# A change to a kernel

A Trainium2 kernel in Tile for eight cores. Each change is traced through the code before it is run; then its result is given, and at the end why.

## The inputs

From the reference program:

~~~python
kernel_name = 'mk_adj_resnorm_d2_adj_r2_f175dc'
_drawn_inputs = setup_float32
def setup_float32(seed: int=0):
    np.random.seed(seed)
    _w = jnp.asarray
    def _rec_inputs():
        import jax
        import jax.numpy as jnp
        _gk = jax.random.key(0)
        x = 7.22e-05 + 1 * jax.random.normal(jax.random.fold_in(_gk, 1), (4096, 256), jnp.float32)
        _w = (1.0 + jnp.arange(4096, dtype=jnp.float32)) ** (-0.5)
        _w = _w / _w.mean()
        _pij = jnp.clip(0.00195312 * _w[:, None] * _w[None, :], 0.0, 1.0)
        _a = jax.random.uniform(jax.random.fold_in(_gk, 2), (4096, 4096)) < _pij
        _a = jnp.logical_or(_a, jnp.eye(4096, dtype=bool))
        _af = _a.astype(jnp.float32)
        _af = _af * jax.random.uniform(jax.random.fold_in(_gk, 3), (4096, 4096), jnp.float32, 0.05, 1)
        adj = _af
        return (x, adj)
    x, adj = _rec_inputs()
    def _L0_gnn_setup():
        import jax, jax.numpy as jnp
        import numpy as np
        N, NFEAT, NHID = (8192, 256, 256)
        def _gc_layer(x, adj, W):
            support = adj @ x
            h = jnp.concatenate([x, support], axis=1)
            return h @ W
        key = jax.random.key(0)
        k1, k2, k3, k4 = jax.random.split(key, 4)
        x = jax.random.normal(k1, (N, NFEAT), dtype=jnp.float32)
        adj = jax.random.uniform(k2, (N, N), dtype=jnp.float32)
        stdv1 = 1.0 / np.sqrt(NHID)
        W1 = jax.random.uniform(k3, (2 * NFEAT, NHID), dtype=jnp.float32, minval=-stdv1, maxval=stdv1)
        W2 = jax.random.uniform(k4, (2 * NHID, NHID), dtype=jnp.float32, minval=-stdv1, maxval=stdv1)
        return {'x': x, 'adj': adj, 'W1': W1, 'W2': W2}
    _L0_gnn_all = _L0_gnn_setup()
    _L0_gnn_in = {k: v for k, v in _L0_gnn_all.items() if k in ('W1', 'W2')}
    del _L0_gnn_all
    def _L1_gnn_setup():
        import jax, jax.numpy as jnp
        import numpy as np
        N = 4096
        D_IN = 256
        D_OUT = 256
        EDGE_P = 0.004
        def _xavier_uniform(key, fan_in, fan_out):
            bound = np.sqrt(6.0 / (fan_in + fan_out))
            return jax.random.uniform(key, (fan_in, fan_out), jnp.float32, -bound, bound)
        key = jax.random.key(0)
        kx, ks, kw, ku = jax.random.split(key, 4)
        x = jax.random.normal(kx, (N, D_IN), dtype=jnp.float32)
        S = (jax.random.uniform(ks, (N, N), dtype=jnp.float32) < EDGE_P).astype(jnp.float32)
        W = _xavier_uniform(kw, D_IN, D_OUT)
        U = _xavier_uniform(ku, D_OUT, D_OUT)
        return {'x': x, 'S': S, 'W': W, 'U': U}
    _L1_gnn_all = _L1_gnn_setup()
    _L1_gnn_in = {k: v for k, v in _L1_gnn_all.items() if k in ('W', 'U')}
    del _L1_gnn_all
    return {'x': x, 'adj': adj, 'L0_gnn_W1': _L0_gnn_in['W1'], 'L0_gnn_W2': _L0_gnn_in['W2'], 'L1_gnn_W': _L1_gnn_in['W'], 'L1_gnn_U': _L1_gnn_in['U']}
def setup_float32(seed=0):
    import zlib
    import numpy as np
    out = dict(_drawn_inputs(seed))
    spreads = {}
    factors = {}
    for name, (base, spread) in spreads.items():
        noise = np.random.default_rng([zlib.crc32(name.encode()), seed]).standard_normal(out[name].shape)
        drawn = base * np.exp(spread * noise) if base else spread * noise
        out[name] = jnp.asarray(drawn.astype(out[name].dtype))
    for name, factor in factors.items():
        out[name] = (out[name] * factor).astype(out[name].dtype)
    return out
def setup_inputs():
    return {k: jnp.asarray(v).astype(jnp.bfloat16) for k, v in setup_float32(0).items()}
~~~

## The kernel

This version passes the check below.

~~~python
import contextlib
import concourse.bass as bass
import concourse.tile as tile
from concourse import mybir
from concourse.libnrt import PhysicalAddress, get_dma_mask_from_physical, logical_to_physical_core_id
from concourse.masks import make_identity
BF = mybir.dt.bfloat16
F32 = mybir.dt.float32
ALU = mybir.AluOpType
ACTF = mybir.ActivationFunctionType
ENG = mybir.EngineType
NEG = -1.0e30
EPS = 1e-5
GROUPS = [list(range(8))]
def input_shard_spec():
    return {"adj": (("core_a", "core_b", "hbm"), None)}
def kernel(tc, ins, outs):
    nc = tc.nc
    x, adj, out = ins["x"], ins["adj"], outs[0]
    pid_sp = nc.sync.partition_id()
    pid_dve = nc.vector.partition_id()
    pid_pool = nc.gpsimd.partition_id()
    with contextlib.ExitStack() as st:
        const = st.enter_context(tc.tile_pool(name="const", bufs=1))
        big = st.enter_context(tc.tile_pool(name="big", bufs=1))
        work = st.enter_context(tc.tile_pool(name="work", bufs=2))
        small = st.enter_context(tc.tile_pool(name="small", bufs=4))
        pa = st.enter_context(tc.tile_pool(name="pa", bufs=1, space=bass.MemoryType.PSUM))
        po = st.enter_context(tc.tile_pool(name="po", bufs=2, space=bass.MemoryType.PSUM))
        tps = []
        def tp_tile(shape, dtype, name):
            tps.append(name)
            return pa.tile(shape, dtype, name="%s%d" % (name, len(tps)), offset=8192 + len(tps) % 2 * 2048)
        ident = const.tile([128, 128], BF, name="ident")
        make_identity(nc, ident[:])
        eps = const.tile([128, 2], F32, name="eps")
        nc.vector.memset(eps[:], EPS)
        mone = const.tile([128, 2], F32, name="mone")
        nc.vector.memset(mone[:], -1.0)
        mhalf = const.tile([128, 2], F32, name="mhalf")
        nc.vector.memset(mhalf[:], -0.5)
        A = [[big.tile([128, 2, 1024], BF, name="A%d%d" % (h, c), tag="abuf", bufs=8) for c in range(4)] for h in range(2)]
        Ad = const.tile([128, 4, 128], BF, name="Ad")
        X = big.tile([128, 32, 256], BF, name="X", tag="xx")
        AT = big.tile([128, 32, 512], BF, name="AT")
        MB = [big.tile([128, 4096], BF, name="MB%d" % t, tag="mb%d" % t) for t in range(4)]
        H1p = [big.tile([128, 2, 8, 256], BF, name="H1%d" % h, tag="h1%d" % h) for h in range(2)]
        H1 = [H1p[s // 2][:, s % 2] for s in range(4)]
        X1p = big.tile([128, 4, 8, 2, 128], BF, name="X1T", tag="xx")
        X1T = [X1p[:, c] for c in range(4)]
        HR = [big.tile([128, 2, 8, 256], BF, name="HR%d" % h, tag="hr%d" % h) for h in range(2)]
        xl = const.tile([128, 4, 256], BF, name="xl")
        W1 = const.tile([128, 4, 256], BF, name="W1")
        W2 = const.tile([128, 4, 256], BF, name="W2")
        Wt = const.tile([128, 2, 256], BF, name="Wt")
        Ut = const.tile([128, 2, 256], BF, name="Ut")
        UT = const.tile([128, 2, 256], BF, name="UT")
        WT = const.tile([128, 2, 256], BF, name="WT")
        V = const.tile([128, 2, 256], BF, name="V")
        Am = const.tile([128, 2, 256], BF, name="Am")
        y1 = const.tile([128, 4, 256], F32, name="y1")
        x1b = const.tile([128, 4, 256], BF, name="x1b")
        ob = const.tile([128, 4, 256], BF, name="ob")
        hl = const.tile([128, 4, 256], BF, name="hl", tag="hl")
        xlT = const.tile([128, 2, 512], BF, name="xlT")
        hlT = const.tile([128, 2, 512], BF, name="hlT")
        x1T = const.tile([128, 4, 2, 128], BF, name="x1T")
        qT = const.tile([128, 4, 2, 128], BF, name="qT")
        def load_a(h, c0, c1):
            return nc.sync.dma_start(out=A[h][c0 // 1024][:, :, c0 % 1024:(c1 - 1) % 1024 + 1],
                                     in_=adj[h * 256:(h + 1) * 256, c0:c1].rearrange("(t p) c -> p t c", p=128))
        def load_at(h, c0, c1):
            nc.sync.dma_start_transpose(out=AT[:, c0 // 128:c1 // 128, h * 256:(h + 1) * 256],
                                        in_=adj[h * 256:(h + 1) * 256, c0:c1])
        def after(inst, *others):
            for o in others:
                tc.add_manual_dep(inst.ins, o.ins.name, mybir.DependencyInfo(
                    mybir.DependencyClass.Sync, mybir.DependencyReason.DATA), reason="dma order")
        def load_x(c0, c1):
            nc.sync.dma_start(out=X[:, c0 // 128:c1 // 128, :],
                              in_=x[c0:c1, :].rearrange("(k p) f -> p k f", p=128))
        def load_w(dst, name):
            return nc.sync.dma_start(out=dst[:], in_=ins[name].rearrange("(k p) f -> p k f", p=128))
        with tc.manual_schedule(engines={ENG.SP}):
            load_w(Ut, "L1_gnn_U")
            load_w(Wt, "L1_gnn_W")
            for c in range(5):
                load_a(0, c * 512, c * 512 + 512)
                load_x(c * 512, c * 512 + 512)
            for h, c in ((1, 0), (0, 5), (1, 1), (0, 6), (1, 2), (1, 3), (1, 4), (0, 7), (1, 5), (1, 6), (1, 7)):
                load_at(h, c * 512, c * 512 + 512)
                if h == 0:
                    load_x(c * 512, c * 512 + 512)
            load_w(W1, "L0_gnn_W1")
            for t in range(4):
                nc.sync.dma_start(out=Ad[:, t, :], in_=adj[t * 128:(t + 1) * 128, bass.ds(pid_sp * 512 + t * 128, 128)])
        def gc_rows(t, selfT, supT, W):
            p = po.tile([128, 256], F32, name="hrow", tag="o")
            for f in range(2):
                nc.tensor.matmul(p[:], selfT[:, f, t * 128:(t + 1) * 128], W[:, f, :], start=(f == 0), stop=False)
            for f in range(2):
                nc.tensor.matmul(p[:], supT[f], W[:, 2 + f, :], start=False, stop=(f == 1))
            return p
        def transpose_rows(src, dst, t0, nt):
            tp = tp_tile([128, 2, nt, 128], BF, "tpr")
            for f in range(2):
                for t in range(nt):
                    nc.tensor.transpose(tp[:, f, t, :], src[:, t0 + t, f * 128:(f + 1) * 128], ident[:])
            nc.vector.tensor_copy(out=dst[:, :, t0 * 128:(t0 + nt) * 128].rearrange("p f (t i) -> p f t i", t=nt), in_=tp[:])
        def ln_stats(*srcs):
            mv = small.tile([128, 2], F32, name="mv")
            stats = (small.tile([128, 1, 6], F32, name="stats") if len(srcs) == 1 else
                     work.tile([128, 256], F32, name="stats2", tag="y", bufs=2)[:, 0:12].rearrange("p (k s) -> p k s", k=2))
            ve = small.tile([128, 1], F32, name="ve")
            rstd = small.tile([128, 1], F32, name="rstd")
            for k, src in enumerate(srcs):
                nc.vector.bn_stats(out=stats[:, k, :], in_=src)
            nc.vector.bn_aggr(out=mv[:], in_=stats[:, :, :].rearrange("p k s -> p (k s)"))
            return mv, ve, rstd
        def ln_rstd(on_act, mv, ve, rstd, bias=None):
            if on_act:
                nc.scalar.activation(ve[:], mv[:, 1:2], ACTF.Sqrt, bias=eps[:, 0:1] if bias is None else bias)
                nc.vector.reciprocal(out=rstd[:], in_=ve[:])
            else:
                nc.vector.tensor_scalar(out=ve[:], in0=mv[:, 1:2], scalar1=EPS, scalar2=None, op0=ALU.add)
                nc.gpsimd.tensor_tensor(out=rstd[:], in0=ve[:], in1=mhalf[:, 0:1], op=ALU.pow)
            return mv, rstd
        def act_table(func):
            warm = small.tile([128, 1], F32, name="warm")
            nc.scalar.activation(warm[:], eps[:, 1:2], func)
        def ln_apply(dst, src, mv, rstd):
            nc.vector.tensor_scalar(out=dst, in0=src, scalar1=mv[:, 0:1], scalar2=rstd[:],
                                    op0=ALU.subtract, op1=ALU.mult)
        with tc.manual_schedule(engines={ENG.PE, ENG.DVE, ENG.Activation, ENG.Pool}):
            acc2 = {}
            def layer2(s, t):
                if s == 0:
                    acc2[t] = pa.tile([128, 512], F32, name="acc2_%d" % t, offset=t * 2048)
                for r in range(8):
                    for f in range(2):
                        nc.tensor.matmul(acc2[t][:, f * 128:(f + 1) * 128], H1[s][:, r, f * 128:(f + 1) * 128],
                                         AT[:, r * 4 + s, t * 128:(t + 1) * 128],
                                         start=(s == 0 and r == 0 and f == 0), stop=(s == 3 and r == 7), skip_group_check=True)
            def evac(on_act, dst, src):
                if on_act:
                    nc.scalar.copy(out=dst, in_=src)
                else:
                    nc.vector.tensor_copy(out=dst, in_=src)
            def wtr(src, dst, on_act):
                tp = tp_tile([128, 2, 2, 128], BF, "tpw")
                for a in range(2):
                    for b in range(2):
                        nc.tensor.transpose(tp[:, b, a, :], src[:, a, b * 128:(b + 1) * 128], ident[:])
                evac(on_act, dst[:].rearrange("p b (a i) -> p b a i", a=2), tp[:])
            def wprep(lT, rr, dst):
                for a in range(2):
                    p = po.tile([128, 256], F32, name="wp", tag="o")
                    for b in range(2):
                        nc.tensor.matmul(p[:], lT[:, b, a * 128:(a + 1) * 128], rr[:, b, :], start=(b == 0), stop=(b == 1))
                    evac(a, dst[:, a, :], p[:])
            with tc.collective(replica_groups=GROUPS, shared_outs=[h_[:] for h_ in H1p], sems=4) as cc:
                acc1 = {}
                def tr1(h, g):
                    tp = tp_tile([128, 4, 2, 128], BF, "tpa")
                    for kk in range(4):
                        for t in range(2):
                            nc.tensor.transpose(tp[:, kk, t, :], A[h][g // 2][:, t, (g % 2 * 4 + kk) * 128:(g % 2 * 4 + kk + 1) * 128], ident[:])
                    dst = AT[:, g * 4:g * 4 + 4, h * 256:(h + 1) * 256]
                    src = tp[:].rearrange("p k t i -> p k (t i)")
                    nc.vector.tensor_copy(out=dst[:, 0:2], in_=src[:, 0:2])
                    nc.scalar.copy(out=dst[:, 2:4], in_=src[:, 2:4])
                def mm1(h, g):
                    if g == 0:
                        acc1[h] = [pa.tile([128, 256], F32, name="acc1_%d%d" % (h, f), offset=(2 * h + f) * 2048) for f in range(2)]
                    ks = range(g * 4, g * 4 + 4)
                    for k, f in [(k, f) for f in range(2) for k in ks] if (h, g) == (1, 7) else [(k, f) for k in ks for f in range(2)]:
                        nc.tensor.matmul(acc1[h][f][:], X[:, k, f * 128:(f + 1) * 128],
                                         AT[:, k, h * 256:(h + 1) * 256], start=(k == 0), stop=(k == 31))
                def evac1(h):
                    s = work.tile([128, 2, 256], BF, name="supT", tag="supT")
                    nc.vector.tensor_copy(out=s[:, 0, :], in_=acc1[h][0][:])
                    nc.scalar.copy(out=s[:, 1, :], in_=acc1[h][1][:])
                    return s
                def rows1(h, s):
                    for tt in range(2):
                        t = 2 * h + tt
                        p = gc_rows(t, xlT, [s[:, f, tt * 128:(tt + 1) * 128] for f in range(2)], W1)
                        if tt == 0:
                            nc.vector.tensor_scalar(out=hl[:, t, :], in0=p[:], scalar1=0.0, scalar2=None, op0=ALU.max)
                        else:
                            nc.scalar.activation(hl[:, t, :], p[:], ACTF.Relu)
                        inc = cc.remote_dma_broadcast_einops(H1[t], hl[:, t, :], remote_sem=cc.sems[t],
                                                             repeat="R p f -> S p R f")
                        cc.wait_inc(cc.sems[t], inc, acquire=[H1[t]])
                nc.vector.memset(qT[:], 0.0)
                wu = po.tile([128, 512], F32, name="wu", tag="o")
                for i in range(4):
                    nc.tensor.matmul(wu[:], qT[:, 0, 0, :], qT[:, 0:2].rearrange("p t f i -> p (t f i)"), start=True, stop=True)
                wtr(Ut, UT, False)
                wtr(Wt, WT, True)
                tr1(0, 0)
                wprep(UT, WT, V)
                tr1(0, 1)
                mm1(0, 0)
                wprep(WT, V, Am)
                for g in range(1, 5):
                    if g < 4:
                        tr1(0, g + 1)
                    mm1(0, g)
                for h, g in ((1, 0), (0, 5), (1, 1), (0, 6), (1, 2), (1, 3), (1, 4)):
                    mm1(h, g)
                nc.vector.tensor_copy(out=xl[:], in_=X[:, bass.ds(pid_dve * 4, 4), :])
                mm1(0, 7)
                s0 = evac1(0)
                transpose_rows(xl, xlT, 0, 4)
                for g in range(5, 7):
                    mm1(1, g)
                rows1(0, s0)
                last_x1 = cc.last_trigger
                mm1(1, 7)
                s1 = evac1(1)
                transpose_rows(hl, hlT, 0, 2)
                rows1(1, s1)
                layer2(0, 0)
            with tc.manual_schedule(engines={ENG.SP}):
                after(load_a(0, 2560, 3072), last_x1)
                load_a(0, 3072, 4096)
                load_a(1, 0, 1024)
                load_a(1, 1024, 2048)
                load_w(W2, "L0_gnn_W2")
                load_a(1, 2048, 3072)
                load_a(1, 3072, 4096)
            def mask(t):
                for c in range(4):
                    mask_piece(t, c)
                mask_diag(t)
            def mask_piece(t, c):
                nc.vector.tensor_scalar(out=MB[t][:, c * 1024:(c + 1) * 1024], in0=A[t // 2][c][:, t % 2, :],
                                        scalar1=0.0, scalar2=NEG, op0=ALU.is_le, op1=ALU.mult)
            def mask_diag(t):
                tmp = work.tile([128, 128], F32, name="dtmp", tag="y", bufs=2)
                nc.vector.tensor_tensor(out=tmp[:], in0=Ad[:, t, :], in1=ident[:], op=ALU.add)
                nc.vector.tensor_scalar(out=MB[t][:, bass.ds(pid_dve * 512 + t * 128, 128)], in0=tmp[:],
                                        scalar1=0.0, scalar2=NEG, op0=ALU.is_le, op1=ALU.mult)
            sup2 = {}
            def evac2(t):
                sup2[t] = work.tile([128, 2, 128], BF, name="sup2", tag="sup2")
                nc.scalar.copy(out=sup2[t][:], in_=acc2[t][:, 0:256].rearrange("p (f i) -> p f i", f=2))
            lnp = {}
            def rows2(t):
                p = gc_rows(t, hlT, [sup2[t][:, f, :] for f in range(2)], W2)
                nc.vector.scalar_tensor_tensor(out=y1[:, t, :], in0=p[:], scalar=0.0, in1=xl[:, t, :],
                                               op0=ALU.max, op1=ALU.add)
                st_ = ln_stats(y1[:, t, :])
                lnp[t] = lambda: ln_rstd(t == 3, *st_)
                if t < 3:
                    lnp[t] = lnp[t]()
            def apply2(t):
                ln_apply(x1b[:, t, :], y1[:, t, :], *lnp[t])
            hr = const.tile([128, 4, 256], BF, name="hr", tag="hl")
            def q_hr(t):
                p = tp_tile([128, 2, 128], F32, "qp")
                for g in range(2):
                    for f in range(2):
                        nc.tensor.matmul(p[:, g, :], Am[:, f, g * 128:(g + 1) * 128], x1T[:, t, f, :],
                                         start=(f == 0), stop=(f == 1))
                nc.scalar.copy(out=qT[:, t], in_=p[:])
                p = po.tile([128, 256], F32, name="hrp", tag="o")
                for f in range(2):
                    nc.tensor.matmul(p[:], x1T[:, t, f, :], Wt[:, f, :], start=(f == 0), stop=(f == 1))
                nc.scalar.copy(out=hr[:, t, :], in_=p[:])
            for t in range(1, 4):
                layer2(0, t)
            mask(0)
            transpose_rows(hl, hlT, 2, 2)
            mask(1)
            layer2(1, 0)
            layer2(1, 1)
            layer2(1, 2)
            layer2(1, 3)
            for c in range(2):
                mask_piece(2, c)
                mask_piece(3, c)
            ms, mx, sp = {}, {}, {}
            def scores(t, c, parts=(0, 1)):
                if 0 not in parts:
                    return score_mm(t, c, parts)
                if c == 0:
                    mx[t] = small.tile([128, 4], F32, name="mx")
                ms[t, c] = big.tile([128, 8, 128], F32, name="ms", tag="abuf", bufs=8)
                sp[t, c] = pa.tile([128, 8, 128], F32, name="scp%d%d" % (t, c), offset=((0, 1, 0)[len(sp)] if len(sp) < 3 else (2, 1, 0)[len(sp) % 3]) * 4096)
                score_mm(t, c, parts)
            def score_mm(t, c, parts):
                for rr in parts:
                    rs = slice(rr * 4, rr * 4 + 4)
                    for f in range(2):
                        nc.tensor.matmul(sp[t, c][:, rs, :], qT[:, t, f, :], X1T[c][:, rs, f, :], start=(f == 0), stop=(f == 1))
            def ttr(t, c):
                mbv = MB[t][:].rearrange("p (r c i) -> p r c i", r=8, c=4)
                nc.vector.tensor_tensor_reduce(
                    out=ms[t, c][:], in0=sp[t, c][:], in1=mbv[:, :, c, :], scale=1.0, scalar=-3.0e38,
                    op0=ALU.add, op1=ALU.max, accum_out=mx[t][:, c:c + 1])
            with tc.collective(replica_groups=GROUPS, shared_outs=[X1p[:], HR[0][:], HR[1][:]], sems=8) as cc:
                def x1_send(t):
                    tp = tp_tile([128, 2, 128], BF, "tpx")
                    for f in range(2):
                        nc.tensor.transpose(tp[:, f, :], x1b[:, t, f * 128:(f + 1) * 128], ident[:])
                    nc.scalar.copy(out=x1T[:, t], in_=tp[:])
                    inc = cc.remote_dma_broadcast_einops(X1T[t], x1T[:, t], remote_sem=cc.sems[t],
                                                         repeat="R p f i -> S p R f i")
                    cc.wait_inc(cc.sems[t], inc, acquire=[X1T[t]])
                def hr_send(t):
                    inc = cc.remote_dma_broadcast_einops(HR[t // 2][:, t % 2], hr[:, t, :], remote_sem=cc.sems[4 + t],
                                                         repeat="R p f -> S p R f")
                    cc.wait_inc(cc.sems[4 + t], inc, acquire=[HR[t // 2][:, t % 2]])
                act_table(ACTF.Sqrt)
                layer2(2, 0)
                layer2(3, 0)
                evac2(0)
                layer2(2, 1)
                rows2(0)
                mask_piece(2, 2)
                mask_piece(3, 2)
                apply2(0)
                layer2(3, 1)
                evac2(1)
                layer2(2, 2)
                rows2(1)
                mask_piece(2, 3)
                mask_piece(3, 3)
                apply2(1)
                x1_send(0)
                layer2(3, 2)
                evac2(2)
                layer2(2, 3)
                rows2(2)
                mask_diag(2)
                x1_send(1)
                q_hr(0)
                hr_send(0)
                apply2(2)
                mask_diag(3)
                layer2(3, 3)
                evac2(3)
                q_hr(1)
                rows2(3)
                x1_send(2)
                lnp[3] = lnp[3]()
                scores(0, 0)
                apply2(3)
                ttr(0, 0)
                q_hr(2)
                scores(0, 1, (0,))
                x1_send(3)
                scores(0, 1, (1,))
                ttr(0, 1)
                q_hr(3)
                act_table(ACTF.Exp)
                hr_send(1)
                hr_send(2)
                hr_send(3)
                for t, c in ((1, 0), (0, 2)):
                    scores(t, c)
                    ttr(t, c)
            es, ls = {}, {}
            PTs = {}
            PTb = [big.tile([128, 4, 8, 128], BF, name="PTb%d" % h, tag="h1%d" % h) for h in range(2)]
            def pt_slot(t, c):
                i = (t * 4 + c) % 13
                if i < 5:
                    PTs[t, c] = work.tile([128, 8, 128], BF, name="PT", tag="PT", bufs=5)[:]
                else:
                    PTs[t, c] = PTb[(i - 5) // 4][:, (i - 5) % 4]
            def softmax(t):
                nm = small.tile([128, 1], F32, name="nm")
                nc.vector.tensor_reduce(out=nm[:], in_=mx[t][:], axis=mybir.AxisListType.X, op=ALU.max, negate=True)
                l = small.tile([128, 4], F32, name="l")
                for c in range(4):
                    e = es[t, c] = work.tile([128, 1024], BF, name="e", tag="e", bufs=8)
                    nc.scalar.activation(e[:], ms[t, c][:].rearrange("p r i -> p (r i)"), ACTF.Exp,
                                         bias=nm[:], accum_out=l[:, c:c + 1])
                    pt_slot(t, c)
                    nc.sync.dma_start_transpose(out=PTs[t, c], in_=e[:])
                ls[t] = l
            pool_tr = {(0, 1), (0, 2), (0, 3), (1, 2), (2, 1)}
            def mult(eng, t, c):
                blk = AT[:].rearrange("p (r c) i -> p c r i", c=4)[:, c, :, t * 128:(t + 1) * 128]
                eng.tensor_tensor(out=PTs[t, c], in0=PTs[t, c], in1=blk, op=ALU.mult)
            def tr(t, c):
                if (t, c) not in pool_tr:
                    mult(nc.vector, t, c)
            ot = {}
            rls = {}
            x1l = UT[:, 0, :]
            epl = const.tile([128, 1], F32, name="epl")
            def recip(t):
                l2 = small.tile([128, 2], F32, name="l2")
                ll = small.tile([128, 1], F32, name="ll")
                rls[t] = small.tile([128, 1], F32, name="rl")
                nc.gpsimd.tensor_tensor(out=l2[:], in0=ls[t][:, 0:2], in1=ls[t][:, 2:4], op=ALU.add)
                nc.gpsimd.tensor_tensor(out=ll[:], in0=l2[:, 0:1], in1=l2[:, 1:2], op=ALU.add)
                if t < 3:
                    nc.gpsimd.tensor_tensor(out=rls[t][:], in0=ll[:], in1=mone[:, 0:1], op=ALU.pow)
                else:
                    rls[t] = ll
            def scale_last():
                nc.vector.tensor_scalar(out=x1l, in0=x1b[:, 3, :], scalar1=rls[3][:], scalar2=None, op0=ALU.mult)
                nc.vector.tensor_scalar(out=epl[:], in0=rls[3][:], scalar1=rls[3][:], scalar2=EPS, op0=ALU.mult, op1=ALU.mult)
            def post(t):
                y = work.tile([128, 256], F32, name="y", tag="y", bufs=2)
                nc.vector.scalar_tensor_tensor(out=y[:], in0=ot[t][:], scalar=rls[t][:], in1=x1b[:, t, :], op0=ALU.mult, op1=ALU.add)
                return y, ln_rstd(False, *ln_stats(y[:]))
            def post2(t, y, st_):
                ln_apply(ob[:, t, :], y[:], *st_)
            CUT = [(0, 192), (192, 256)]
            fin = contextlib.ExitStack()
            OB, OBp = [], []
            def alloc_out():
                for t in range(2):
                    o_ = big.tile([128, 2, 8, 256], BF, name="OB%d" % t, tag="mb%d" % t)
                    OBp.append(o_)
                    OB.extend(o_[:, k] for k in range(2))
            def open_out():
                return fin.enter_context(tc.collective(replica_groups=GROUPS, shared_outs=[o_[:] for o_ in OBp], sems=5))
            def phys_of(arm, rank):
                return logical_to_physical_core_id(arm.logical - arm.logical % 8 + rank, arm.node_id_4, trn_type="TRN2")
            def send_out(*pieces):
                rows = out[:, :].rearrange("(r t p) f -> t p r f", t=4, p=128)
                for arm in tc.SwitchCoreId([ENG.Pool, ENG.SP], n=128):
                    me, root = arm.logical % 8, phys_of(arm, 0)
                    pa_ = PhysicalAddress.from_phys(root)
                    if me == 0:
                        if pieces[0][0] == 0:
                            cc.wait_entry_barrier(synchronizes=[])
                        for t in sorted({p_[0] for p_ in pieces}):
                            nc.sync.dma_start(out=rows[t, :, 0], in_=ob[:, t, :])
                    for t, r0, r1, sem in pieces:
                        if r0 <= me < r1:
                            cc.remote_dma(OB[t][:, me, :], ob[:, t, :], remote_sem=cc.sems[sem], pid=pa_.pnc,
                                          routing_id=pa_.rid, dma_engine_mask=get_dma_mask_from_physical(int(arm) % 128, root))
                        elif me == 0:
                            total = sum(get_dma_mask_from_physical(phys_of(arm, r), root).bit_count() for r in range(r0, r1))
                            cc.wait_inc(cc.sems[sem], total, acquire=[OB[t][:, r0:r1]])
                            nc.sync.dma_start(out=rows[t, :, r0:r1], in_=OB[t][:, r0:r1])
            for t in range(4):
                dg = AT[:, :, t * 128:(t + 1) * 128][:, bass.ds(pid_pool * 4 + t, 1), :].rearrange("p o i -> p (o i)")
                nc.gpsimd.tensor_tensor(out=dg, in0=dg, in1=ident[:], op=ALU.add)
            scores(0, 3)
            ttr(0, 3)
            softmax(0)
            queue = [(t, c) for t in (1, 2, 3) for c in range(4)][1:]
            lag = []
            def drain(n):
                while len(lag) > n:
                    t, c = lag.pop(0)
                    ttr(t, c)
                    if c == 3:
                        softmax(t)
            def fill(n=1):
                if queue:
                    lag.append(queue.pop(0))
                    scores(*lag[-1])
                    drain(n)
                else:
                    drain(0)
            for i in range(4):
                fill()
            for c in range(1, 4):
                mult(nc.gpsimd, 0, c)
            drain(0)
            tr(0, 0)
            fill()
            pend = None
            for i in range(16):
                t, g = i // 4, i % 4
                if g == 0:
                    ot[t] = po.tile([128, 256], F32, name="o", tag="o") if t < 3 else [pa.tile([128, b - a], F32, name="o3_%d" % a, offset=k * 2048) for k, (a, b) in enumerate(CUT)]
                if i == 0:
                    alloc_out()
                    recip(0)
                    mult(nc.gpsimd, 1, 2)
                if i < 3:
                    fill(2)
                    fill(2)
                if i == 2:
                    mult(nc.gpsimd, 2, 1)
                if i == 3:
                    drain(1)
                    tr(1, 0)
                    drain(0)
                    tr(1, 1)
                if i == 4:
                    tr(1, 3)
                if 4 < i < 13:
                    tr((i + 3) // 4, (i + 3) % 4)
                parts_ = [(ot[t][:], slice(0, 256))] if t < 3 else [(ot[t][k][:], slice(*ab)) for k, ab in enumerate(CUT)]
                if i == 15:
                    for dst, fs in parts_:
                        nc.tensor.matmul(dst, ident[:], x1l[:, fs], start=False, stop=False)
                for dst, fs in parts_:
                    for r in range(8):
                        nc.tensor.matmul(dst, PTs[t, g][:, r, :], HR[g // 2][:, g % 2, r, fs],
                                         start=(g == 0 and r == 0), stop=(g == 3 and r == 7))
                if i == 12:
                    scale_last()
                if g == 0 and t > 0:
                    pend = post(t - 1)
                if g == 1 and t > 0:
                    post2(t - 1, *pend)
                    if t < 3:
                        recip(t)
                    if t == 2:
                        recip(3)
                        act_table(ACTF.Sqrt)
                        cc = open_out()
                        send_out((0, 1, 8, 0), (1, 1, 8, 1))
                    if t == 3:
                        send_out((2, 1, 8, 2))
            y3 = work.tile([128, 256], F32, name="y", tag="y", bufs=2)
            st3 = ln_stats(ot[3][0][:], ot[3][1][:])
            for (a, b), src in zip(CUT, ot[3]):
                nc.scalar.copy(out=y3[:, a:b], in_=src[:])
            mv3, ve3, rstd3 = st3
            nc.scalar.activation(ve3[:], mv3[:, 1:2], ACTF.Sqrt, bias=epl[:])
            nc.vector.tensor_scalar(out=y3[:, 160:256], in0=y3[:, 160:256], scalar1=mv3[:, 0:1], scalar2=None, op0=ALU.subtract)
            nc.vector.reciprocal(out=rstd3[:], in_=ve3[:])
            ln_apply(ob[:, 3, 0:160], y3[:, 0:160], mv3, rstd3)
            nc.scalar.activation(ob[:, 3, 160:256], y3[:, 160:256], ACTF.Copy, scale=rstd3[:])
            send_out((3, 1, 4, 3), (3, 4, 8, 4))
            fin.close()
~~~

## The check

Each version is built for the chip and then run in the instruction-level simulator with its race detector on. The run must end, and the outputs must be finite and agree with the reference within bounds. A version can fail by a data race, a semaphore race, a deadlock, NaN or inf, wrong values, a read of memory that it has not written, or a refusal by the build. The simulator fills memory that was never written with NaN and refuses most reads of bytes that still belong to an earlier tile. Tile gives a tile its slot at its first write; tiles of one tag take their slots in the order in which the code first writes them, while other ready work may be reordered; a deadlock over slots is found when the kernel is built.

## Change 1, to the kernel above

~~~diff
--- before.py
+++ after.py
@@ -522,9 +522,10 @@
                 nc.scalar.copy(out=y3[:, a:b], in_=src[:])
             mv3, ve3, rstd3 = st3
             nc.scalar.activation(ve3[:], mv3[:, 1:2], ACTF.Sqrt, bias=epl[:])
-            nc.vector.tensor_scalar(out=y3[:, 160:256], in0=y3[:, 160:256], scalar1=mv3[:, 0:1], scalar2=None, op0=ALU.subtract)
+            nc.vector.tensor_scalar(out=y3[:, 124:192], in0=y3[:, 124:192], scalar1=mv3[:, 0:1], scalar2=None, op0=ALU.subtract)
+            nc.gpsimd.tensor_scalar(out=ob[:, 3, 192:256], in0=y3[:, 192:256], scalar1=mv3[:, 0:1], scalar2=ve3[:], op0=ALU.subtract, op1=ALU.divide)
             nc.vector.reciprocal(out=rstd3[:], in_=ve3[:])
-            ln_apply(ob[:, 3, 0:160], y3[:, 0:160], mv3, rstd3)
-            nc.scalar.activation(ob[:, 3, 160:256], y3[:, 160:256], ACTF.Copy, scale=rstd3[:])
+            ln_apply(ob[:, 3, 0:124], y3[:, 0:124], mv3, rstd3)
+            nc.scalar.activation(ob[:, 3, 124:192], y3[:, 124:192], ACTF.Copy, scale=rstd3[:])
             send_out((3, 1, 4, 3), (3, 4, 8, 4))
             fin.close()
~~~

### Trace

1. The diff, line by line.
 - The VectorE mean subtraction on `y3` moves from columns 160:256 to 124:192, still in place, F32 in SBUF.
 - A new `nc.gpsimd.tensor_scalar` writes `ob[:, 3, 192:256]` (BF) from `y3[:, 192:256]`, with pointer scalars `mv3[:, 0:1]` and `ve3[:]`, ops subtract then divide.
 - `ln_apply` shrinks from 0:160 to 0:124.
 - The ScalarE Copy with `scale=rstd3[:]` moves from 160:256 to 124:192.
 - No PSUM bank, semaphore, tag or tile is added.

2. Column coverage of `ob[:, 3, :]`. VectorE writes 0..123, ScalarE 124..191, GpSimd 192..255. The counts are 124 + 68 + 64 = 256, so there is no hole and no overlap. For 124:192 the chain is subtract by VectorE, then multiply by `rstd3` on ScalarE, as before on 160:256. Columns 192:256 are no longer subtracted in place, so the GpSimd instruction sees raw `y3`, as it needs. Columns 0:124 are raw too, and `ln_apply` subtracts there.

3. Value of the new piece. `ve3` is written by `nc.scalar.activation(ve3[:], mv3[:, 1:2], ACTF.Sqrt, bias=epl[:])`, thus sqrt(var + eps·l²). `rstd3` is its reciprocal. (y − mean) / ve3 equals (y − mean) · rstd3 up to rounding. Could the operands be reversed? The default form with op0 subtract is in0 − scalar1, as `ln_apply` uses it; op1 divide then takes that result over scalar2. No reverse flag appears. The divisor is positive, since `epl` is l²·EPS with l at least about 1, so no zero division arises.

4. Who writes `y3[:, 192:256]`? The loop `for (a, b), src in zip(CUT, ot[3])` runs twice: (0,192) from `ot[3][0]`, then (192,256) from `ot[3][1]`, both `nc.scalar.copy`. The new read therefore waits on the second ScalarE copy. `mv3` comes from `bn_aggr` on VectorE, `ve3` from ScalarE Sqrt. Tile records the read-after-write edges and emits semaphores, all outside any critical section. The wait is across engines, so issue order is not relied on.

5. Could the GpSimd read touch PSUM? `y3` is a `work` tile, `mv3` and `ve3` are `small` tiles, and `ob` is in `const`, all SBUF. The Trainium skill's PSUM page bars GpSimd from PSUM; no operand here is there. Scalars `mv3[:, 0:1]` and `ve3[:]` are both F32 [128, 1], so the shared scalar dtype rule is met. Output shape [128, 64] matches the input.

6. Is divide legal on Pool in a two-op `tensor_scalar` with pointer scalars? The kernel already runs `tensor_tensor` with `ALU.pow` and `ALU.mult` on this engine, with a BF output in `mult`. The Trainium skill describes GpSimd as a software engine doing ordinary elementwise arithmetic, at fp32, but does not list which ALU operations its `tensor_scalar` takes. No printed line refuses it; some risk of H remains here.

7. Neighbours on Pool. Before it come the earlier `send_out` calls, whose `SwitchCoreId([ENG.Pool, ENG.SP], n=128)` closes before these lines; the next, `send_out((3, 1, 4, 3), (3, 4, 8, 4))`, follows in code. Does the final send read `ob[:, 3, :]` before the GpSimd write lands? `cc.remote_dma(OB[t][:, me, :], ob[:, t, :], ...)` for ranks 1..7 and the sync DMA `rows[t, :, 0]` for rank 0 both name all of `ob[:, 3, :]`. Tile gains the Pool writer as a third producer beside VectorE and ScalarE. If the send issues from Pool, program order alone would not make the writes of all eight cores visible, as the GPSIMD page warns; Tile's tracked edge supplies the completion wait.

8. Order within the manual schedule of PE, DVE, Activation and Pool: does a cycle appear? Pool waits on Sqrt and copies on ScalarE; ScalarE's later Copy waits on VectorE's reciprocal; VectorE's reciprocal waits on Sqrt. None waits on the new Pool instruction. Only the send does, and it stands after it on Pool.

9. Sharing of `y3` by writers: VectorE writes 124:192 while Pool reads 192:256, disjoint bytes (496..767 against 768..1023). `ob` columns 124 and 192 begin at bytes 248 and 384 of row 3, element-aligned for BF. VectorE and Pool may contend for the shared port, which only delays.

10. Slots: `mv`, `ve`, `y` tags gain no allocation, and no later tile of those tags is written, so the extended life of `ve3` blocks nothing.

11. The riskiest new access is the final send's read of `ob[:, 3, 192:256]` after a Pool write, closed by the tracked dependency on the `ob` tile. The residual doubt is the divide on Pool. The forecast is a pass.

Verdict before the run: it passes the check (chance of passing: 83 in 100).

### Result

The version was refused by the build.

~~~text
AssertionError: tensor_scalar on nc.gpsimd: op0=subtract and op1=divide must each be one of bypass, add, subtract, mult, max, min, is_equal, is_gt, is_ge, is_le, is_lt, the Pool engine's TENSOR_SCALAR op set (neuron-cc: NCC_IXCG966 "Instruction engine check failed (Pool)"; a bit-vector op pair is a Vector-engine-only form there, NCC_IBIR766). not_equal and the bit-vector ops run on nc.vector.tensor_scalar; divide, pow, mod and abs_max on neither engine's tensor_scalar
~~~

## Trying a fix

The message refuses the added `nc.gpsimd.tensor_scalar` on `ob[:, 3, 192:256]`. Its op0=subtract is in the Pool set that the message lists; its op1=divide is not. Step 6 only doubted the divide. The message also bars divide from VectorE's `tensor_scalar`, so a change of engine would not help. The repair must scale by 1/`ve3` with an allowed operation. `rstd3` already holds that reciprocal, and step 3 showed that the two forms agree up to rounding, so op1 becomes mult with `rstd3[:]`. The line stood before `nc.vector.reciprocal(out=rstd3[:], in_=ve3[:])`, where `rstd3` is still unwritten, so it must move behind that line. This keeps the 64 columns on Pool. Every other printed `tensor_scalar` uses only subtract, mult, add, max or is_le, so the slip stands nowhere else.

~~~diff
--- before.py
+++ after.py
@@ -524,6 +524,6 @@
             nc.scalar.activation(ve3[:], mv3[:, 1:2], ACTF.Sqrt, bias=epl[:])
             nc.vector.tensor_scalar(out=y3[:, 124:192], in0=y3[:, 124:192], scalar1=mv3[:, 0:1], scalar2=None, op0=ALU.subtract)
-            nc.gpsimd.tensor_scalar(out=ob[:, 3, 192:256], in0=y3[:, 192:256], scalar1=mv3[:, 0:1], scalar2=ve3[:], op0=ALU.subtract, op1=ALU.divide)
             nc.vector.reciprocal(out=rstd3[:], in_=ve3[:])
+            nc.gpsimd.tensor_scalar(out=ob[:, 3, 192:256], in0=y3[:, 192:256], scalar1=mv3[:, 0:1], scalar2=rstd3[:], op0=ALU.subtract, op1=ALU.mult)
             ln_apply(ob[:, 3, 0:124], y3[:, 0:124], mv3, rstd3)
             nc.scalar.activation(ob[:, 3, 124:192], y3[:, 124:192], ACTF.Copy, scale=rstd3[:])
~~~

Subtract and mult are both in the printed Pool set, and both pointer scalars are F32 [128, 1]. Pool now waits for the reciprocal, which waits only for the Sqrt, so no cycle forms. The pieces still cover 124 + 68 + 64 = 256 columns, and no tile is added. The remaining risk is a second refusal or a race at the final send that the build error hid; the tracked dependency on `ob` should close the latter. A pass is likely. Chance of passing: 90 in 100.

The patched version passed the check.

The run confirms that the build accepts subtract and mult on Pool and that no second fault was hidden; it was not run on a chip. The patch cures the fault for the check and keeps the 64 columns on Pool. It gives up Pool's independence of VectorE's reciprocal. "waits only for the Sqrt" is too narrow: VectorE's subtraction on `y3[:, 124:192]` stands before the reciprocal.

## Why change 1 failed

The deciding rule comes from the message: both ops of a Pool `tensor_scalar` must be in that instruction's own set, and divide is in no such set on Pool or VectorE. Before the change nothing tested it: the kernel's printed Pool arithmetic was all `tensor_tensor`, and this tail's scaling was a multiplication by `rstd3`, on VectorE and ScalarE.

On a chip. The build refuses this version, so no program exists and nothing reaches a chip.

The trace in hindsight. Step 6 went wrong. It asked the deciding question and left it with "No printed line refuses it; some risk of H remains here", and step 11 then forecast a pass. It leaned on `ALU.pow` and `ALU.mult` running on this engine, but those stand in `tensor_tensor`, a different instruction, and the message lists pow itself as refused in `tensor_scalar` on both engines.

The kernel before the change held a hint: `ln_apply` multiplies by a reciprocal with `op1=ALU.mult`, and no line divides in a `tensor_scalar`. That is a hint and not proof; the operation set is a rule of the build that had to be known.

Step 3's formula is right. It could not save the divide, but it is what lets the patched version put the multiplication by `rstd3` in its place. The column counts of step 2 and the byte ranges of step 9 hold.

To carry over. When a change puts a `tensor_scalar` on GpSimd or VectorE, or gives one a new operation, check each ALU op against that instruction's own set on that engine; an op accepted in Pool's `tensor_tensor`, such as pow, shows nothing about `tensor_scalar`.
